# A change to a kernel

A Trainium2 kernel in raw Bass. Each change is traced through the code before it is run; then its result is given, and at the end why.

## The inputs

From the reference program:

~~~python
kernel_name = 'mk_adaln_ffn_d1_seqx_r2_4d28c3'
~~~

The reference program's inputs, by name, type and shape:

~~~text
x: float32 [8, 512, 2048]
itok_B_1_7: int32 [8]
L0_cond_weight: float32 [2048, 2048]
L0_cond_bias: float32 [2048]
L0_cond_lora_a_weights: float32 [8, 16, 2048]
L0_cond_lora_b_weights: float32 [8, 2048, 16]
L0_cond_scaling_factors: float32 [8]
L0_ffn_codes: int32 [2048, 2048]
L0_ffn_absmax: float32 [65536]
L0_ffn_bias: float32 [2048]
~~~

## The kernel

This version passes the check below. Parts that the changes do not touch are left out, as marked.

~~~python
import numpy as np
import concourse.bass as bass
from concourse import mybir
from contextlib import ExitStack
def adaln_ffn_kernel(
    nc: bass.Bass,
    x: bass.AP,
    itok: bass.AP,
    weight: bass.AP,
    bias1: bass.AP,
    lora_a: bass.AP,
    lora_b: bass.AP,
    scaling: bass.AP,
    codes: bass.AP,
    absmax: bass.AP,
    bias2: bass.AP,
    identity: bass.AP,
    rank_of: bass.AP,
    adapter_of: bass.AP,
    restack: bass.AP,
    out: bass.AP,
):
    F32, F32R = mybir.dt.float32, mybir.dt.float32r
    I32, I16, BF16 = mybir.dt.int32, mybir.dt.int16, mybir.dt.bfloat16
    ALU, ACT = mybir.AluOpType, mybir.ActivationFunctionType
    P = 128
    NB, S, D = x.shape
    KT = D // P
    NA, R = lora_a.shape[0], lora_a.shape[1]
    QBLOCK = 64
    NQ = D // QBLOCK
    HI, LO = 0, 1
# ... lines 33 to 36 left out
    ZERO_CODE = 7
    STEP = 14
    LADDER = STEP << 7
    def rung(k):
        return float(np.float32(NF4[k])) * 2.0 ** (127 - STEP * abs(k - ZERO_CODE))
    CHUNKS = [256, 256, 384, 384, 384, 384]
    assert sum(CHUNKS) == D and CHUNKS[0] == 2 * P
    NCH = len(CHUNKS)
    LAST = NCH - 1
    O0 = [D - sum(CHUNKS[:c + 1]) for c in range(NCH)]
    OT = [n // P for n in CHUNKS]
    WQ_COLS = max(CHUNKS)
    QD = 512
    NJ = D // QD
    UT = KT // NJ
    DT = QD // P
    PIECE0 = [NJ * sum(OT[:c]) for c in range(NCH + 1)]
    TILES = KT + 1
    G = TILES * NCH
    STEPS = KT + 2
    BUF0 = [[NJ * sum(1 for cc in range(c) if OT[cc] > u) for u in range(3)] for c in range(NCH + 1)]
    DEQ_OPS = 13
    BLOCKS = 2 * NJ
    NST = 4
    HALVES, HO = 2, D // 2
    COL = [D - (h + 1) * HO for h in range(HALVES)]
    NO = HO // 512
    ACC = 2 * NO
    PT = 256
    PAIRS = NB * S // PT
    K_LORA = 3 * R + 4
    TURN = {t: ([2 * (t - 4), 2 * (t - 4) + 1] if t < 8 else [t]) for t in range(4, KT)}
    LOW_STEPS = range(1, 1 + KT // 2)
    RESTACK_STEP, LORA_STEP = 11, 14
    PLACE = [8, 9, 10, 11, 0, 1, 2, 3, 4, 5, 12, 13, 14, 15, 6, 7]
    XG = 2
    LOADED = KT // XG
    MAKE, LOAD = "make", "load"
    FIRST_SLOTS = {KT - 4: [0, 1, 2], KT - 3: [3, 4, 5], KT - 2: [6, 7, 8], KT - 1: [9, 10, 11],
                   KT: [12, 13, 14], KT + 1: [15]}
    b_cols = nc.dram_tensor("b_cols", [D, NA * R], F32).ap()
    wt_d = nc.dram_tensor("wt_d", [KT, P, D], F32).ap()
    a_sel_d = nc.dram_tensor("a_sel_d", [NB, P, KT * 2 * R], F32).ap()
    g_d = [nc.dram_tensor(f"g_d{i}", [NB * R, D], F32).ap() for i in range(2)]
    bt_d = [nc.dram_tensor(f"bt_d{i}", [2, D], F32).ap() for i in range(2)]
    xt_d = nc.dram_tensor("xt_d", [P, PAIRS, KT, PT], F32).ap()
    low_d = nc.dram_tensor("low_d", [PAIRS, K_LORA, PT], F32).ap()
    ctx = ExitStack()
    with ctx:
        sem = lambda name: ctx.enter_context(nc.semaphore(name))
        base = (nc.sbuf_base + 31) // 32 * 32
        KB = 1024
        def at(name, kb, shape, dt):
            return nc.alloc_sbuf_tensor_at(name, shape, dt, offset=base + int(kb * KB))
# ... lines 91 to 103 left out
        absm = at("absm", 190, [P, D // P, NQ], F32)
        sel = at("sel", 198, [P, NB, R], F32)
        sel_s = at("sel_s", 198.5, [P, NB, R], F32)
        b1_nat = at("b1_nat", 199, [P, KT], F32)
        b1_hl = at("b1_hl", 199.0625, [P, KT, 2], F32R)
        rank_c = at("rank_c", 199.25, [P, R], F32)
        adapt_c = at("adapt_c", 199.3125, [P, 1], F32)
        scale_c = at("scale_c", 199.34375, [P, 1], F32)
        ids_i = at("ids_i", 199.375, [P, NB], I32)
        ids_f = at("ids_f", 199.40625, [P, NB], F32)
        ids_w = at("ids_w", 199.4375, [P, NB], F32)
        hit = at("hit", 199.46875, [P, NB], F32)
        bias_l = at("bias_l", 199.5, [P, 1], F32)
        bias_h = at("bias_h", 199.53125, [P, 1], F32)
        a_nat = at("a_nat", 48, [P, D], F32)
        a_sel = at("a_sel", 56, [P, NB, KT, 2, R], F32)
        x_nat = [at(f"x_nat{i}", 176 * i, [P, 2, D], F32) for i in range(2)]
        x_t = at("x_t", 16, [P, KT, 2, PT], F32R)
        wt = at("wt", 48, [P, KT, 2, HO], F32R)
# ... lines 123 to 127 left out
        ident = at("ident", 206, [P, P], F32)
        rst = at("rst", 206.5, [2 * R, 3 * R], F32)
        ps = [ctx.enter_context(nc.psum_tensor(f"ps{i}", [P, 512], F32)) for i in range(8)]
        acc1, tr1, a_ps, g_ps = ps[0:2], ps[2:5], ps[5:7], ps[7]
        block_ps = [ps[0], ps[1], ps[6], ps[7]]
        tr_first = ps[4:7]
        acc2, rst_ps, tr2, low_ps = ps[0:4], ps[4], ps[5:7], ps[7]
        s_const = sem("const_loaded")
        s_small = sem("small_loaded")
        s_a_nat = sem("a_nat_loaded")
        s_bcols = sem("b_cols_stored")
        s_sel = sem("sel_chain")
        s_a_mm = sem("a_selected")
        s_a_hi = sem("a_hi_done")
        s_a_lo = sem("a_lo_done")
        s_a_st = sem("a_sel_stored")
        s_b1hi = sem("b1_hi_done")
        s_b1 = sem("b1_split")
        s_absm = sem("absmax_loaded")
# ... lines 147 to 193 left out
        def piece_at(c, j, u, ahead):
            u += ahead
            while c < NCH and u >= OT[c]:
                u -= OT[c]
                if isinstance(j, int) and j == NJ - 1:
                    c, j = c + 1, 0
                else:
                    j = j + 1
            return (c, j, u) if c < NCH else None
        def number(c, j, u):
            return PIECE0[c] + u + j * OT[c]
        def wqt_part(c, hl, j, u):
            t = wq_t[c % 2]
            return t[:, hl, bass.ds(j * DT, DT), u * P:(u + 1) * P]
        def groups(eng, c, step):
            first = BLOCKS // UT if c == 0 else 0
            with eng.Fori(first, NJ - 1) as j:
                for u in range(UT):
                    step(j, u)
            for u in range(UT):
                step(NJ - 1, u)
        def piece_of_step(c, j, u):
            if c == 0:
                return (1, 2 * j - NJ + u // 2, u % 2)
            return (c + 1, j, u) if c + 1 < NCH and u < OT[c + 1] else None
        @block.sync
        def _(sp):
            def load_codes(c, j, u):
                sp.wait_ge(s_ladder, number(c, j, u) + 1)
                row = O0[c] + u * P
                sp.dma_start(code_t[u][:, :], codes[row:row + P, bass.ds(j * QD, QD)]).then_inc(s_code[u], 16)
            def load_tile(c, s_static, s, src):
                g0 = TILES * c + s_static
                g = TILES * c + s
                sp.wait_ge(s_wlo, 2 * g + 2)
                dst = w_nat[g0 % 2][:, :, :]
                if src.shape[1] != KT:
                    dst = dst.rearrange("p k i -> p (k i)").rearrange("p (t i) -> p t i", t=src.shape[1])
                sp.dma_start(dst, src).then_inc(s_w[g0 % 2], 16)
            def w_src(s):
                return weight.rearrange("(t p) i -> p t i", p=P)[:, :, bass.ds(s * P, P)]
            def block_src(s):
                q, half = divmod(s, 2)
                return weight.rearrange("(t p) i -> p t i", p=P)[:, q * DT:(q + 1) * DT,
                                                                 half * UT * P:(half + 1) * UT * P]
            b_src = b_cols.rearrange("(t p) r -> p t r", p=P)
            def store_wt(c, u, s):
                sp.wait_ge(s_evac1, 2 + STEPS * c + s + 1)
                n = CHUNKS[c]
                dst = wt_d.rearrange("k p o -> p k o")[:, bass.ds(s, 1), O0[c]:O0[c] + n].rearrange(
                    "p k o -> p (k o)")
                sp.dma_start(dst, wt_st[u % NST][:, 0:n]).then_inc(s_wtst[u % NST], 16)
            def store_g(c):
                sp.wait_ge(s_ghi, c + 1)
                sp.wait_ge(s_bthi, c + 1)
                sp.wait_ge(s_glo, 2 * (c + 1))
                cols = slice(O0[c], O0[c] + CHUNKS[c])
                for hl in (HI, LO):
                    sp.dma_start(g_d[hl][:, cols], g_hl[hl][:, 0:CHUNKS[c]]).then_inc(s_gst, 16)
                    sp.dma_start(bt_d[hl][:, cols], bt_hl[hl][:, 0:CHUNKS[c]]).then_inc(s_gst, 16)
            def store_slot(pp, j):
                sp.wait_ge(s_xraw, pp * KT + j + 1)
                dst = xt_d[:, bass.ds(pp, 1), j, :].rearrange("p n t -> p (n t)")
                sp.dma_start(dst, x_st[j % 2][:, :]).then_inc(s_xst[j % 2], 16)
            x_p = x.rearrange("b (q u p) d -> p (b q) u d", u=2, p=P)
            o_p = out.rearrange("b (q u p) d -> p (b q) u d", u=2, p=P)
            def load_a(b):
                src = a_sel_d.rearrange("b p f -> p b f")[:, bass.ds(b, 1), :].rearrange("p b f -> p (b f)")
                sp.dma_start(a_b[:, :, :].rearrange("p k r -> p (k r)").bitcast(F32), src).then_inc(s_ab, 16)
            def load_g(h, b):
                cols = slice(COL[h], COL[h] + HO)
                for row, hl in ((0, HI), (R, LO), (2 * R, HI)):
                    sp.dma_start(g_b[row:row + R, :].bitcast(F32), g_d[hl][bass.ds(b * R, R), cols]
                                 ).then_inc(s_gb, 16)
                for hl in (HI, LO):
                    row = 3 * R + 2 * hl
                    sp.dma_start(g_b[row:row + 2, :].bitcast(F32), bt_d[hl][:, cols]).then_inc(s_gb, 16)
            def load_x(par, pp, upper):
                cols = slice(HO, D) if upper else slice(0, HO)
                src = x_p[:, bass.ds(pp, 1), :, cols].rearrange("p n u d -> p (n u) d")
                sp.dma_start(x_nat[par][:, :, cols], src).then_inc((s_xb if upper else s_xa)[par], 16)
            for q in s_wtst + s_xst + [s_lowst]:
                sp.sem_inc(q, 16)
            load_codes(0, 0, 0)
            load_codes(0, 0, 1)
            load_tile(0, 0, 0, block_src(0))
            sp.dma_start(absm[:, :, :], absmax.rearrange("(t p b) -> p t b", p=P, b=NQ)).then_inc(s_absm, 16)
            load_tile(0, 1, 1, block_src(1))
            sp.dma_start(ids_i[:, :], itok.partition_broadcast(P)).then_inc(s_small, 16)
            sp.dma_start(scale_c[:, :], bass.AP(scaling.tensor, scaling.offset, [[1, NA], [0, R], [1, 1]])
                         ).then_inc(s_small, 16)
            sp.dma_start(b1_nat[:, :], bias1.rearrange("(t p) -> p t", p=P),
                         allow_slow_non_contiguous=True).then_inc(s_small, 16)
            sp.dma_start(rank_c[:, :], rank_of).then_inc(s_const, 16)
            sp.dma_start(adapt_c[:, :], adapter_of).then_inc(s_const, 16)
            sp.dma_start(ident[:, :], identity).then_inc(s_const, 16)
            sp.dma_start(rst[:, :], restack).then_inc(s_const, 16)
            sp.dma_start(a_nat[:, :], lora_a.rearrange("a r i -> (a r) i")).then_inc(s_a_nat, 16)
            for s in range(BLOCKS):
                if s >= 2:
                    load_tile(0, s, s, block_src(s))
                load_codes(*piece_at(0, s // OT[0], s % OT[0], 2))
                if s == 3:
                    for a in range(NA):
                        sp.dma_start(b_cols[:, a * R:(a + 1) * R], lora_b[a]).then_inc(s_bcols, 16)
                if s == 5:
                    sp.wait_ge(s_a_hi, 4)
                    sp.wait_ge(s_a_lo, 4)
                    sp.dma_start(a_sel_d.rearrange("b p f -> p b f"),
                                 a_sel[:, :, :, :, :].rearrange("p b k h r -> p b (k h r)")).then_inc(s_a_st, 16)
            for c in range(NCH):
                def step(j, u):
                    s = j * UT + u
                    static = isinstance(j, int)
                    load_tile(c, u, s, w_src(s))
                    if static and s == 1 and c:
                        store_wt(c - 1, KT - 1, KT - 1)
                    if static and s == 2 and c:
                        store_g(c - 1)
                    if static and s == 2 and c == LAST:
                        sp.wait_ge(s_mm1, STEPS * c)
                        load_x(0, 0, False)
                        load_x(0, 0, True)
                        sp.wait_ge(s_tr1, 2 + PIECE0[NCH])
                        load_x(1, 1, False)
                        load_x(1, 1, True)
                        sp.wait_ge(s_a_st, 16)
                        load_a(0)
                    if not static or s >= 3:
                        if c == 0 and static and s < BLOCKS + 4:
                            ready = {BLOCKS: [], BLOCKS + 1: range(0, UT), BLOCKS + 2: [],
                                     BLOCKS + 3: range(UT, BLOCKS + 1)}[s]
                            for r in ready:
                                store_wt(0, r, r)
                        else:
                            store_wt(c, u + 1, s - 3)
                    piece = piece_of_step(c, j, u)
                    nxt = piece and piece_at(*piece, 2)
                    if nxt:
                        load_codes(*nxt)
                    if c == LAST and static and s >= KT - 1:
                        for t in range(KT - 4, s - 2):
                            for i in FIRST_SLOTS[t]:
                                store_slot(0, i)
# ... lines 338 to 343 left out
                            step(j, u)
                for u in range(UT):
                    step(NJ - 1, u)
                if c == 0:
                    sp.wait_ge(s_bcols, 16 * NA)
                load_tile(c, KT, KT, b_src)
                if c:
# ... lines 351 to 372 left out
            def load_slots(pp, g):
                dst = x_t[:, g * XG:(g + 1) * XG, LO, :].bitcast(F32)
                src = xt_d[:, bass.ds(pp - PAIRS, 1), g * XG:(g + 1) * XG, :]
                sp.dma_start(dst, src.rearrange("p n k t -> p (n k) t")).then_inc(s_xld[g], 16)
            def low_of(pp):
                return low_d.rearrange("n k t -> k n t")[:, bass.ds(pp, 1), :].rearrange("k n t -> k (n t)")
            def store_pair(h, b, w):
                pp = (h * NB + b) * 2 + w
                for u in range(2):
                    sp.wait_ge(s_evac2, ACC * (pp + 1) + NO * (u + 1))
                    dst = o_p[:, bass.ds(2 * b + w, 1), u, COL[h]:COL[h] + HO].rearrange("p n d -> p (n d)")
                    sp.dma_start(dst, x_nat[w][:, u, COL[h]:COL[h] + HO]).then_inc(s_out[w], 16)
# ... lines 385 to 441 left out
        def _(pool):
            def split_lo(c, u, s, half):
                g0, g = TILES * c + u, TILES * c + s
                par, rows = g0 % 2, slice(half * KT // 2, (half + 1) * KT // 2)
                pool.wait_ge(s_whi, 2 * g + half + 1)
                nc.gpsimd.tensor_tensor(w_hl[par][:, LO, rows, :], w_nat[par][:, rows, :],
                                        w_hl[par][:, HI, rows, :].bitcast(F32), ALU.subtract).then_inc(s_wlo, 1)
            pool.sem_inc(s_wlo, 4)
            for c in range(NCH):
                with pool.Fori(0, NJ) as j:
                    for u in range(UT):
                        for half in range(2):
                            split_lo(c, u, j * UT + u, half)
                for half in range(2):
                    split_lo(c, KT, KT, half)
            for h in range(HALVES):
                for t in range(KT):
                    place = PLACE[t]
                    pool.wait_ge(s_wthi, h * KT + t + 1)
                    nc.gpsimd.tensor_tensor(wt[:, place, LO, :], wt[:, place, LO, :].bitcast(F32),
                                            wt[:, place, HI, :].bitcast(F32), ALU.subtract).then_inc(s_wtlo, 1)
        @block.scalar
        def _(act):
            def make_ladders(c, j, u):
                cnt = BUF0[c][u] + j
                act.wait_ge(s_code[u], 16 * (cnt + 1))
                act.wait_ge(s_piece, number(c, j, u) + 1)
                nc.scalar.activation(ladder[u][:, 0, :], code_t[u][:, :], ACT.Relu, bias=bias_l[:, 0:1],
                                     scale=float(LADDER))
                nc.scalar.activation(ladder[u][:, 1, :], code_t[u][:, :], ACT.Relu, bias=bias_h[:, 0:1],
                                     scale=-float(LADDER)).then_inc(s_ladder, 1)
            def piece_hi(c, j, u):
                act.wait_ge(s_tr1, 2 + number(c, j, u) + 1)
                nc.scalar.copy(wqt_part(c, HI, j, u), tr1[u][:, :].rearrange("p (t o) -> p t o", t=DT)
                               ).then_inc(s_qhi, 1)
            def split_hi(g0, g):
                par = g0 % 2
                act.wait_ge(s_w[par], 16 * (g0 // 2 + 1) + 8 * (g - g0))
                for half in range(2):
                    rows = slice(half * KT // 2, (half + 1) * KT // 2)
                    nc.scalar.copy(w_hl[par][:, HI, rows, :], w_nat[par][:, rows, :]).then_inc(s_whi, 1)
            def evacuate(c, u, j, src):
                act.wait_ge(s_wtst[u], 16 * (1 + NJ * c + j))
                nc.scalar.copy(wt_st[u][:, 0:CHUNKS[c]], src).then_inc(s_evac1, 1)
            def load_wt(h, t):
                act.dma_start(wt[:, PLACE[t], LO, :].bitcast(F32), wt_d[t, :, COL[h]:COL[h] + HO]
                              ).then_inc(s_wt[t], 16)
            def wt_hi(h, t):
                act.wait_ge(s_wt[t], 16 * (h + 1))
                nc.scalar.copy(wt[:, PLACE[t], HI, :], wt[:, PLACE[t], LO, :].bitcast(F32)).then_inc(s_wthi, 1)
            def stage_and_hi(j, bank):
                nc.scalar.copy(x_st[j % 2][:, :], bank[:, 0:PT]).then_inc(s_xraw, 1)
                nc.scalar.copy(x_t[:, j, HI, :], bank[:, 0:PT]).then_inc(s_xhi, 1)
            def first_hi(t):
                for j in FIRST_SLOTS.get(t, ()):
                    act.wait_ge(s_tr2, j + 1)
                    act.wait_ge(s_xst[j % 2], 16 * (1 + j // 2))
                    stage_and_hi(j, tr_first[j % 3])
            act.wait_ge(s_sel, 2)
            make_ladders(0, 0, 0)
            make_ladders(0, 0, 1)
            split_hi(0, 0)
            split_hi(1, 1)
            act.wait_ge(s_small, 48)
            nc.scalar.copy(b1_hl[:, :, HI], b1_nat[:, :]).then_inc(s_b1hi, 1)
            def piece_step(c, j, u):
                nxt = piece_at(c, j, u, 2)
                if nxt:
                    make_ladders(*nxt)
                piece_hi(c, j, u)
            for q in range(4):
                act.wait_ge(s_a_mm, q + 1)
                dst = a_sel[:, :, q * 4:(q + 1) * 4, HI, :].bitcast(F32R).rearrange("p b k r -> p k b r")
                nc.scalar.copy(dst, a_ps[q % 2][:, :].rearrange("p (k b r) -> p k b r", k=4, b=NB)
                               ).then_inc(s_a_hi, 1)
            n = CHUNKS[0]
            for u in range(OT[0]):
                piece_step(0, 0, u)
            for q in range(NJ):
                for half in range(2):
                    act.wait_ge(s_mm1, 2 * q + half + 1)
                    split_hi(2 * q + half + 2, 2 * q + half + 2)
                    if q == NJ - 1:
                        for u in range(UT):
                            i = half * UT + u
                            evacuate(0, u, half, block_ps[i // 2][:, i % 2 * n:(i % 2 + 1) * n])
                    else:
                        piece_step(0, q + 1, half)
            act.wait_ge(s_a_st, 16)
            for c in range(NCH):
                n = CHUNKS[c]
                if c == LAST:
                    act.wait_ge(s_piece, 2 + PIECE0[NCH])
                    for q in s_wtst:
                        act.wait_ge(q, 16 * (1 + NJ * (NCH - 2)))
                    load_wt(0, 0)
                    load_wt(0, 1)
                def step(j, u):
                    s = j * UT + u
                    g0, g = TILES * c + u, TILES * c + s
                    act.wait_ge(s_mm1, STEPS * c + s + 1)
                    if not (isinstance(s, int) and g + 2 >= G):
                        split_hi(g0 + 2, g + 2)
                    piece = piece_of_step(c, j, u)
                    if piece:
                        piece_step(*piece)
                    evacuate(c, u, j, acc1[u % 2][:, 0:n])
                    if c == LAST and isinstance(s, int):
                        first_hi(s)
                groups(act, c, step)
                if c == LAST:
                    act.wait_ge(s_wlo, 4 + 2 * G)
                    load_wt(0, 2)
# ... lines 555 to 580 left out
            def slot_hi(pp, j):
                act.wait_ge(s_tr2, pp * KT + j + 1)
                act.wait_ge(s_xst[j % 2], 16 * (1 + pp * KT // 2 + j // 2))
                stage_and_hi(j, tr2[j % 2])
            def loaded_hi(pp, j):
                act.wait_ge(s_xld[j // XG], 16 * (pp - PAIRS + 1))
                nc.scalar.copy(x_t[:, j, HI, :], x_t[:, j, LO, :].bitcast(F32)).then_inc(s_xhi, 1)
            def pair_hi(pp, h, mode, weights=None):
                if h:
                    for j in range(KT):
                        loaded_hi(pp + 1, j)
                    return
                for t in range(KT):
                    if weights == "rest":
                        if t == 2:
                            act.wait_ge(s_gst, 4 * 16 * NCH)
                            load_wt(0, KT - 2)
                            load_wt(0, KT - 1)
# ... lines 599 to 638 left out
        def _(dve):
            count = [0]
            def link(ins):
                count[0] += 1
                ins.then_inc(s_sel, 1)
                dve.wait_ge(s_sel, count[0])
# ... lines 645 to 650 left out
            dve.sem_inc(s_evac2, ACC)
            nc.vector.memset(low_st[:, :].bitcast(F32), 1.0).then_inc(s_lstone, 1)
            link(nc.vector.memset(bias_l[:, :], -float(ZERO_CODE * LADDER)))
            link(nc.vector.memset(bias_h[:, :], float(ZERO_CODE * LADDER)))
            dve.wait_ge(s_small, 48)
            dve.wait_ge(s_const, 64)
            link(nc.vector.tensor_copy(ids_f[:, :], ids_i[:, :]))
            link(nc.vector.tensor_scalar(ids_w[:, :], ids_f[:, :], 0.0, float(NA), ALU.is_lt, ALU.mult))
            link(nc.vector.tensor_tensor(ids_w[:, :], ids_w[:, :], ids_f[:, :], ALU.add))
            link(nc.vector.tensor_scalar(ids_w[:, :], ids_w[:, :], 0.0, float(NA - 1), ALU.max, ALU.min))
            link(nc.vector.tensor_scalar(hit[:, :], ids_w[:, :], adapt_c[:, 0:1], None, ALU.is_equal))
            link(nc.vector.tensor_tensor(sel[:, :, :], hit[:, :].unsqueeze(2).to_broadcast([P, NB, R]),
                                         rank_c[:, :].unsqueeze(1).to_broadcast([P, NB, R]), ALU.mult))
            link(nc.vector.tensor_scalar(sel_s[:, :, :], sel[:, :, :], scale_c[:, 0:1], None, ALU.mult))
            dve.wait_ge(s_b1hi, 1)
            nc.vector.tensor_tensor(b1_hl[:, :, LO], b1_nat[:, :], b1_hl[:, :, HI].bitcast(F32),
                                    ALU.subtract).then_inc(s_b1, 1)
            def dequantise(c, j, u, between=lambda: None):
                n = number(c, j, u)
                up = ladder[u][:, 0, :].bitcast(BF16)
                down = ladder[u][:, 1, :].bitcast(BF16)
                a, b, e, d = (t[:, :] for t in deq)
                V = [float(np.float32(v)) for v in NF4]
                ts, tt, stt = nc.vector.tensor_scalar, nc.vector.tensor_tensor, nc.vector.scalar_tensor_tensor
                def after(k):
                    dve.wait_ge(s_dq, n * DEQ_OPS + k + 1)
                def tell(ins):
                    ins.then_inc(s_dq, 1)
                dve.wait_ge(s_ladder, 2 + n + 1)
                dve.wait_ge(s_piece, 2 + n)
                tell(ts(a, up, rung(14), V[13], ALU.mult, ALU.max))
                tell(ts(b, up, rung(12), V[11], ALU.mult, ALU.max))
                tell(ts(e, down, rung(0), V[1], ALU.mult, ALU.min))
                tell(ts(d, down, rung(2), V[3], ALU.mult, ALU.min))
                after(1)
                tell(stt(a, a, V[15], b, ALU.min, ALU.min))
                after(3)
                tell(tt(e, e, d, ALU.max))
                between()
                after(4)
                tell(ts(b, up, rung(10), V[9], ALU.mult, ALU.max))
                after(5)
                tell(ts(d, down, rung(4), V[5], ALU.mult, ALU.min))
                after(6)
                tell(tt(a, a, b, ALU.min))
                after(7)
                tell(tt(e, e, d, ALU.max))
                after(9)
                tell(stt(e, down, rung(6), e, ALU.mult, ALU.max))
                after(10)
                tell(stt(e, up, rung(8), e, ALU.mult, ALU.add))
                after(11)
                tell(tt(a, a, e, ALU.min))
                after(12)
                dve.wait_ge(s_tr1, n + 1)
                tt(wq_nat[u][:, :].rearrange("p (q e) -> p q e", e=QBLOCK),
                   a.rearrange("p (q e) -> p q e", e=QBLOCK),
                   absm[:, O0[c] // P + u, bass.ds(j * (QD // QBLOCK), QD // QBLOCK)].unsqueeze(2)
                   .to_broadcast([P, QD // QBLOCK, QBLOCK]), ALU.mult).then_inc(s_piece, 1)
            def piece_lo(c, j, u):
                dve.wait_ge(s_qhi, number(c, j, u) + 1)
                hi = wqt_part(c, HI, j, u)
                nc.vector.tensor_tensor(wqt_part(c, LO, j, u), tr1[u][:, :].rearrange("p (t o) -> p t o", t=DT),
                                        hi.bitcast(F32), ALU.subtract).then_inc(s_qlo, 1)
            def piece_step(c, j, u):
                nxt = piece_at(c, j, u, 1)
                if nxt:
                    dequantise(*nxt, lambda: piece_lo(c, j, u))
                else:
                    piece_lo(c, j, u)
            dve.wait_ge(s_absm, 16)
            dequantise(0, 0, 0)
            for q in range(4):
                dve.wait_ge(s_a_hi, q + 1)
                nc.vector.tensor_tensor(a_sel[:, :, q * 4:(q + 1) * 4, LO, :].rearrange("p b k r -> p k b r"),
                                        a_ps[q % 2][:, :].rearrange("p (k b r) -> p k b r", k=4, b=NB),
                                        a_sel[:, :, q * 4:(q + 1) * 4, HI, :].rearrange("p b k r -> p k b r"),
                                        ALU.subtract).then_inc(s_a_lo, 1)
            for j in range(NJ):
                for u in range(OT[0]):
                    piece_step(0, j, u)
            def slot_lo(pp, j, bank):
                dve.wait_ge(s_xhi, pp * KT + j + 1)
                nc.vector.tensor_tensor(x_t[:, j, LO, :], bank[:, 0:PT], x_t[:, j, HI, :].bitcast(F32),
                                        ALU.subtract).then_inc(s_xlo, 1)
            def first_lo(t):
                for j in FIRST_SLOTS.get(t, ()):
                    slot_lo(0, j, tr_first[j % 3])
            for c in range(NCH):
                n = CHUNKS[c]
                def step(j, u):
                    piece = piece_of_step(c, j, u)
                    if piece:
                        piece_step(*piece)
                if c < LAST:
                    groups(dve, c, step)
                else:
                    for t in range(KT + 1):
                        first_lo(t)
                dve.wait_ge(s_bias2, 16 * (c + 1))
                dve.wait_ge(s_evac1, 2 + STEPS * (c + 1))
# ... lines 752 to 761 left out
            def loaded_lo(pp, j):
                dve.wait_ge(s_xhi, pp * KT + j + 1)
                nc.vector.tensor_tensor(x_t[:, j, LO, :], x_t[:, j, LO, :].bitcast(F32),
                                        x_t[:, j, HI, :].bitcast(F32), ALU.subtract).then_inc(s_xlo, 1)
            def pair_lo(h, b, w, mode):
                pp = (h * NB + b) * 2 + w
                for t in range(KT):
                    if h and t == 0:
                        dve.wait_ge(s_xa[w], 16 * (NB + b + 1))
                    if t == KT - 1:
                        for k in range(ACC):
                            u, q = divmod(k, NO)
                            dve.wait_ge(s_acc, ACC * pp + k + 1)
                            res = x_nat[w][:, u, COL[h] + q * 512:COL[h] + (q + 1) * 512]
                            nc.vector.tensor_tensor(res, acc2[k][:, :], res, ALU.add).then_inc(s_evac2, 1)
                    if t == RESTACK_STEP and h == 0:
                        dve.wait_ge(s_lsthi, pp + 1)
                        rows = slice(2 * R, 3 * R)
                        nc.vector.tensor_tensor(low_st[rows, :], rst_ps[rows, 0:PT],
                                                low_st[rows, :].bitcast(F32), ALU.subtract).then_inc(s_lst, 1)
                    if mode == MAKE:
                        for j in TURN.get(t, ()):
                            slot_lo(pp + 1, j, tr2[j % 2])
                    if mode == LOAD and 3 <= t:
                        loaded_lo(pp + 1, t - 3)
                if mode == LOAD:
                    for j in range(KT - 3, KT):
                        loaded_lo(pp + 1, j)
# ... lines 790 to 798 left out
            pair_lo(1, NB - 1, 1, None)
        @block.tensor
        def _(pe):
            pe.wait_ge(s_a_nat, 16)
            pe.wait_ge(s_const, 64)
            pe.wait_ge(s_sel, 9)
            for q in range(4):
                if q >= 2:
                    pe.wait_ge(s_a_lo, q - 1)
                for t in range(4):
                    i = 4 * q + t
                    last = nc.tensor.matmul(a_ps[q % 2][:, t * P:(t + 1) * P], a_nat[:, i * P:(i + 1) * P],
                                            sel[:, :, :].rearrange("p b r -> p (b r)"), start=True, stop=True)
                last.then_inc(s_a_mm, 1)
            def transpose_piece(c, j, u):
                n = number(c, j, u)
                pe.wait_ge(s_piece, 2 + n + 1)
                pe.wait_ge(s_qlo, n + 1)
                for t in range(DT):
                    last = nc.tensor.transpose(tr1[u][:, t * P:(t + 1) * P], wq_nat[u][:, t * P:(t + 1) * P],
                                               ident[:, :])
                last.then_inc(s_tr1, 1)
            def three(out_ap, hi_t, lo_t, hi_m, lo_m, first, last, **kw):
                nc.tensor.matmul(out_ap, hi_t, hi_m, start=first, stop=False, **kw)
                nc.tensor.matmul(out_ap, hi_t, lo_m, start=False, stop=False, **kw)
                return nc.tensor.matmul(out_ap, lo_t, hi_m, start=False, stop=last, **kw)
            def transpose_slot(pp, w, j, bank):
                for u in range(2):
                    last = nc.tensor.transpose(bank[:, u * P:(u + 1) * P], x_nat[w][:, u, j * P:(j + 1) * P],
                                               ident[:, :])
                last.then_inc(s_tr2, 1)
            def first_slots(t):
                for j in FIRST_SLOTS.get(t, ()):
                    if j == 0:
                        pe.wait_ge(s_xa[0], 16)
                        pe.wait_ge(s_xb[0], 16)
                    if j >= 3:
                        pe.wait_ge(s_xlo, j)
                    transpose_slot(0, 0, j, tr_first[j % 3])
            n = CHUNKS[0]
            for s in range(BLOCKS):
# ... lines 840 to 842 left out
                        transpose_piece(0, 0, u)
                if half == 0:
                    pe.wait_ge(s_qlo, 2 + OT[0] * (q + 1))
                if s == 0:
                    pe.wait_ge(s_a_lo, 4)
                pe.wait_ge(s_wlo, 4 + 2 * (s + 1))
                t = w_hl[s % 2]
                for u in range(UT):
# ... lines 851 to 862 left out
            for c in range(NCH):
# ... lines 864 to 866 left out
                def tile_products(u, s):
                    par = (TILES * c + u) % 2
                    pe.wait_ge(s_wlo, 4 + 2 * (TILES * c + s) + 2)
                    pe.wait_ge(s_evac1, STEPS * c + s + 1)
                    t = w_hl[par]
                    for k in range(KT):
                        last = three(acc1[u % 2][:, 0:n], t[:, HI, k, :], t[:, LO, k, :],
                                     wq[:, HI, k, 0:n], wq[:, LO, k, 0:n], k == 0, k == KT - 1)
                    last.then_inc(s_mm1, 1)
                def step(j, u):
                    tile_products(u, j * UT + u)
                    piece = piece_of_step(c, j, u)
                    if piece:
                        transpose_piece(*piece)
                    if c == LAST and isinstance(j, int):
                        first_slots(j * UT + u)
                if c == LAST:
                    groups(pe, c, step)
                else:
                    with pe.Fori(BLOCKS // UT if c == 0 else 0, NJ) as j:
                        for u in range(UT):
# ... lines 888 to 892 left out
                for k in range(KT):
                    nc.tensor.matmul(acc1[1][0:2, 0:n], b1_hl[:, k, :], wq[:, HI, k, 0:n],
                                     start=(k == 0), stop=False)
                    last = nc.tensor.matmul(acc1[1][0:2, 0:n], b1_hl[:, k, :], wq[:, LO, k, 0:n],
                                            start=False, stop=(k == KT - 1))
                last.then_inc(s_mm1, 1)
                if c == LAST:
                    first_slots(KT + 1)
                pe.wait_ge(s_evac1, 2 + STEPS * c + KT + 1)
                if c:
                    pe.wait_ge(s_glo, 2 * c)
                nc.tensor.matmul(g_ps[:, 0:n], sel_s[:, :, :].rearrange("p b r -> p (b r)"), v_sb[:, 0:n],
                                 start=True, stop=True).then_inc(s_gmm, 1)
            pe.wait_ge(s_evac1, 2 + STEPS * NCH)
            def pair_products(h, b, w, mode):
# ... lines 908 to 967 left out
_INS = ['x', 'itok_B_1_7', 'L0_cond_weight', 'L0_cond_bias', 'L0_cond_lora_a_weights', 'L0_cond_lora_b_weights',
        'L0_cond_scaling_factors', 'L0_ffn_codes', 'L0_ffn_absmax', 'L0_ffn_bias']
def kernel(**inputs):
# ... lines 971 to 982 left out
    for name in _INS + list(consts):
        a = np.ascontiguousarray(inputs[name] if name in _INS else consts[name])
        arrays[f"in_{name}_dram"] = a
        args.append(nc.dram_tensor(f"in_{name}_dram", a.shape, mybir.dt.from_np(a.dtype), kind="ExternalInput").ap())
    shape = tuple(inputs['x'].shape)
    args.append(nc.dram_tensor("out_0_dram", shape, mybir.dt.float32, kind="ExternalOutput").ap())
# ... lines 989 to 992 left out
~~~

## The check

Each version is built for the chip and then run in the instruction-level simulator with its race detector on. The run must end, and the outputs must be finite and agree with the reference within bounds. A version can fail by a data race, a semaphore race, a deadlock, NaN or inf, wrong values, a read of memory that it has not written, or a refusal by the build. The simulator fills memory that was never written with NaN and refuses most reads of bytes that still belong to an earlier tile.

## Change 1, to the kernel above

~~~diff
--- before.py
+++ after.py
@@ -114,9 +114,10 @@
         ids_w = at("ids_w", 199.4375, [P, NB], F32)
         hit = at("hit", 199.46875, [P, NB], F32)
         bias_l = at("bias_l", 199.5, [P, 1], F32)
+        warm = at("warm", 199.5625, [P, 1], F32)
         bias_h = at("bias_h", 199.53125, [P, 1], F32)
-        a_nat = at("a_nat", 48, [P, D], F32)
-        a_sel = at("a_sel", 56, [P, NB, KT, 2, R], F32)
+        a_nat = at("a_nat", 40, [P, D], F32)
+        a_sel = at("a_sel", 24, [P, NB, KT, 2, R], F32)
         x_nat = [at(f"x_nat{i}", 176 * i, [P, 2, D], F32) for i in range(2)]
         x_t = at("x_t", 16, [P, KT, 2, PT], F32R)
         wt = at("wt", 48, [P, KT, 2, HO], F32R)
@@ -128,7 +129,7 @@
         ident = at("ident", 206, [P, P], F32)
         rst = at("rst", 206.5, [2 * R, 3 * R], F32)
         ps = [ctx.enter_context(nc.psum_tensor(f"ps{i}", [P, 512], F32)) for i in range(8)]
-        acc1, tr1, a_ps, g_ps = ps[0:2], ps[2:5], ps[5:7], ps[7]
+        acc1, tr1, a_ps, g_ps = ps[0:2], ps[2:5], ps[2:6], ps[7]
         block_ps = [ps[0], ps[1], ps[6], ps[7]]
         tr_first = ps[4:7]
         acc2, rst_ps, tr2, low_ps = ps[0:4], ps[4], ps[5:7], ps[7]
@@ -205,11 +206,13 @@
         def wqt_part(c, hl, j, u):
             t = wq_t[c % 2]
             return t[:, hl, bass.ds(j * DT, DT), u * P:(u + 1) * P]
-        def groups(eng, c, step):
+        def groups(eng, c, step, select_a):
             first = BLOCKS // UT if c == 0 else 0
             with eng.Fori(first, NJ - 1) as j:
                 for u in range(UT):
                     step(j, u)
+            if c == LAST:
+                select_a()
             for u in range(UT):
                 step(NJ - 1, u)
         def piece_of_step(c, j, u):
@@ -276,8 +279,9 @@
                 sp.sem_inc(q, 16)
             load_codes(0, 0, 0)
             load_codes(0, 0, 1)
+            sp.dma_start(absm[:, :, :], absmax.rearrange("(t p b) -> p t b", p=P, b=NQ)).then_inc(s_absm, 16)
             load_tile(0, 0, 0, block_src(0))
-            sp.dma_start(absm[:, :, :], absmax.rearrange("(t p b) -> p t b", p=P, b=NQ)).then_inc(s_absm, 16)
+            load_codes(*piece_at(0, 0, 0, 2))
             load_tile(0, 1, 1, block_src(1))
             sp.dma_start(ids_i[:, :], itok.partition_broadcast(P)).then_inc(s_small, 16)
             sp.dma_start(scale_c[:, :], bass.AP(scaling.tensor, scaling.offset, [[1, NA], [0, R], [1, 1]])
@@ -288,19 +292,14 @@
             sp.dma_start(adapt_c[:, :], adapter_of).then_inc(s_const, 16)
             sp.dma_start(ident[:, :], identity).then_inc(s_const, 16)
             sp.dma_start(rst[:, :], restack).then_inc(s_const, 16)
-            sp.dma_start(a_nat[:, :], lora_a.rearrange("a r i -> (a r) i")).then_inc(s_a_nat, 16)
             for s in range(BLOCKS):
                 if s >= 2:
                     load_tile(0, s, s, block_src(s))
-                load_codes(*piece_at(0, s // OT[0], s % OT[0], 2))
+                if s:
+                    load_codes(*piece_at(0, s // OT[0], s % OT[0], 2))
                 if s == 3:
                     for a in range(NA):
                         sp.dma_start(b_cols[:, a * R:(a + 1) * R], lora_b[a]).then_inc(s_bcols, 16)
-                if s == 5:
-                    sp.wait_ge(s_a_hi, 4)
-                    sp.wait_ge(s_a_lo, 4)
-                    sp.dma_start(a_sel_d.rearrange("b p f -> p b f"),
-                                 a_sel[:, :, :, :, :].rearrange("p b k h r -> p b (k h r)")).then_inc(s_a_st, 16)
             for c in range(NCH):
                 def step(j, u):
                     s = j * UT + u
@@ -312,13 +311,12 @@
                         store_g(c - 1)
                     if static and s == 2 and c == LAST:
                         sp.wait_ge(s_mm1, STEPS * c)
+                        sp.dma_start(a_nat[:, :], lora_a.rearrange("a r i -> (a r) i")).then_inc(s_a_nat, 16)
                         load_x(0, 0, False)
                         load_x(0, 0, True)
                         sp.wait_ge(s_tr1, 2 + PIECE0[NCH])
                         load_x(1, 1, False)
                         load_x(1, 1, True)
-                        sp.wait_ge(s_a_st, 16)
-                        load_a(0)
                     if not static or s >= 3:
                         if c == 0 and static and s < BLOCKS + 4:
                             ready = {BLOCKS: [], BLOCKS + 1: range(0, UT), BLOCKS + 2: [],
@@ -331,6 +329,14 @@
                     nxt = piece and piece_at(*piece, 2)
                     if nxt:
                         load_codes(*nxt)
+                    if c == LAST and static and s == KT - UT:
+                        sp.wait_ge(s_a_hi, 4)
+                        sp.wait_ge(s_a_lo, 4)
+                        sp.dma_start(a_sel_d.rearrange("b p f -> p b f"),
+                                     a_sel[:, :, :, :, :].rearrange("p b k h r -> p b (k h r)")).then_inc(s_a_st, 16)
+                    if c == LAST and static and s == KT - 2:
+                        sp.wait_ge(s_a_st, 16)
+                        load_a(0)
                     if c == LAST and static and s >= KT - 1:
                         for t in range(KT - 4, s - 2):
                             for i in FIRST_SLOTS[t]:
@@ -474,12 +480,14 @@
                 act.wait_ge(s_tr1, 2 + number(c, j, u) + 1)
                 nc.scalar.copy(wqt_part(c, HI, j, u), tr1[u][:, :].rearrange("p (t o) -> p t o", t=DT)
                                ).then_inc(s_qhi, 1)
-            def split_hi(g0, g):
+            def split_hi(g0, g, between=lambda: None):
                 par = g0 % 2
                 act.wait_ge(s_w[par], 16 * (g0 // 2 + 1) + 8 * (g - g0))
                 for half in range(2):
                     rows = slice(half * KT // 2, (half + 1) * KT // 2)
                     nc.scalar.copy(w_hl[par][:, HI, rows, :], w_nat[par][:, rows, :]).then_inc(s_whi, 1)
+                    if half == 0:
+                        between()
             def evacuate(c, u, j, src):
                 act.wait_ge(s_wtst[u], 16 * (1 + NJ * c + j))
                 nc.scalar.copy(wt_st[u][:, 0:CHUNKS[c]], src).then_inc(s_evac1, 1)
@@ -493,41 +501,47 @@
                 nc.scalar.copy(x_st[j % 2][:, :], bank[:, 0:PT]).then_inc(s_xraw, 1)
                 nc.scalar.copy(x_t[:, j, HI, :], bank[:, 0:PT]).then_inc(s_xhi, 1)
             def first_hi(t):
+                if t == KT - 3:
+                    act.wait_ge(s_a_st, 16)
                 for j in FIRST_SLOTS.get(t, ()):
                     act.wait_ge(s_tr2, j + 1)
                     act.wait_ge(s_xst[j % 2], 16 * (1 + j // 2))
                     stage_and_hi(j, tr_first[j % 3])
             act.wait_ge(s_sel, 2)
+            nc.scalar.activation(warm[:, :], bias_l[:, :], ACT.Relu)
             make_ladders(0, 0, 0)
             make_ladders(0, 0, 1)
             split_hi(0, 0)
             split_hi(1, 1)
             act.wait_ge(s_small, 48)
             nc.scalar.copy(b1_hl[:, :, HI], b1_nat[:, :]).then_inc(s_b1hi, 1)
-            def piece_step(c, j, u):
+            def piece_ladders(c, j, u):
                 nxt = piece_at(c, j, u, 2)
                 if nxt:
                     make_ladders(*nxt)
+            def piece_step(c, j, u):
+                piece_ladders(c, j, u)
                 piece_hi(c, j, u)
-            for q in range(4):
-                act.wait_ge(s_a_mm, q + 1)
-                dst = a_sel[:, :, q * 4:(q + 1) * 4, HI, :].bitcast(F32R).rearrange("p b k r -> p k b r")
-                nc.scalar.copy(dst, a_ps[q % 2][:, :].rearrange("p (k b r) -> p k b r", k=4, b=NB)
-                               ).then_inc(s_a_hi, 1)
+            def select_a():
+                for q in range(4):
+                    act.wait_ge(s_a_mm, q + 1)
+                    dst = a_sel[:, :, q * 4:(q + 1) * 4, HI, :].bitcast(F32R).rearrange("p b k r -> p k b r")
+                    nc.scalar.copy(dst, a_ps[q][:, :].rearrange("p (k b r) -> p k b r", k=4, b=NB)
+                                   ).then_inc(s_a_hi, 1)
             n = CHUNKS[0]
             for u in range(OT[0]):
                 piece_step(0, 0, u)
             for q in range(NJ):
                 for half in range(2):
                     act.wait_ge(s_mm1, 2 * q + half + 1)
-                    split_hi(2 * q + half + 2, 2 * q + half + 2)
+                    split_hi(2 * q + half + 2, 2 * q + half + 2,
+                             lambda: q + 1 < NJ and piece_hi(0, q + 1, half))
                     if q == NJ - 1:
                         for u in range(UT):
                             i = half * UT + u
                             evacuate(0, u, half, block_ps[i // 2][:, i % 2 * n:(i % 2 + 1) * n])
                     else:
-                        piece_step(0, q + 1, half)
-            act.wait_ge(s_a_st, 16)
+                        piece_ladders(0, q + 1, half)
             for c in range(NCH):
                 n = CHUNKS[c]
                 if c == LAST:
@@ -540,15 +554,15 @@
                     s = j * UT + u
                     g0, g = TILES * c + u, TILES * c + s
                     act.wait_ge(s_mm1, STEPS * c + s + 1)
+                    piece = piece_of_step(c, j, u)
                     if not (isinstance(s, int) and g + 2 >= G):
-                        split_hi(g0 + 2, g + 2)
-                    piece = piece_of_step(c, j, u)
+                        split_hi(g0 + 2, g + 2, lambda: piece and piece_hi(*piece))
                     if piece:
-                        piece_step(*piece)
+                        piece_ladders(*piece)
                     evacuate(c, u, j, acc1[u % 2][:, 0:n])
                     if c == LAST and isinstance(s, int):
                         first_hi(s)
-                groups(act, c, step)
+                groups(act, c, step, select_a)
                 if c == LAST:
                     act.wait_ge(s_wlo, 4 + 2 * G)
                     load_wt(0, 2)
@@ -592,7 +606,7 @@
                     return
                 for t in range(KT):
                     if weights == "rest":
-                        if t == 2:
+                        if t == 9:
                             act.wait_ge(s_gst, 4 * 16 * NCH)
                             load_wt(0, KT - 2)
                             load_wt(0, KT - 1)
@@ -652,19 +666,6 @@
             nc.vector.memset(low_st[:, :].bitcast(F32), 1.0).then_inc(s_lstone, 1)
             link(nc.vector.memset(bias_l[:, :], -float(ZERO_CODE * LADDER)))
             link(nc.vector.memset(bias_h[:, :], float(ZERO_CODE * LADDER)))
-            dve.wait_ge(s_small, 48)
-            dve.wait_ge(s_const, 64)
-            link(nc.vector.tensor_copy(ids_f[:, :], ids_i[:, :]))
-            link(nc.vector.tensor_scalar(ids_w[:, :], ids_f[:, :], 0.0, float(NA), ALU.is_lt, ALU.mult))
-            link(nc.vector.tensor_tensor(ids_w[:, :], ids_w[:, :], ids_f[:, :], ALU.add))
-            link(nc.vector.tensor_scalar(ids_w[:, :], ids_w[:, :], 0.0, float(NA - 1), ALU.max, ALU.min))
-            link(nc.vector.tensor_scalar(hit[:, :], ids_w[:, :], adapt_c[:, 0:1], None, ALU.is_equal))
-            link(nc.vector.tensor_tensor(sel[:, :, :], hit[:, :].unsqueeze(2).to_broadcast([P, NB, R]),
-                                         rank_c[:, :].unsqueeze(1).to_broadcast([P, NB, R]), ALU.mult))
-            link(nc.vector.tensor_scalar(sel_s[:, :, :], sel[:, :, :], scale_c[:, 0:1], None, ALU.mult))
-            dve.wait_ge(s_b1hi, 1)
-            nc.vector.tensor_tensor(b1_hl[:, :, LO], b1_nat[:, :], b1_hl[:, :, HI].bitcast(F32),
-                                    ALU.subtract).then_inc(s_b1, 1)
             def dequantise(c, j, u, between=lambda: None):
                 n = number(c, j, u)
                 up = ladder[u][:, 0, :].bitcast(BF16)
@@ -686,11 +687,11 @@
                 tell(stt(a, a, V[15], b, ALU.min, ALU.min))
                 after(3)
                 tell(tt(e, e, d, ALU.max))
-                between()
                 after(4)
                 tell(ts(b, up, rung(10), V[9], ALU.mult, ALU.max))
                 after(5)
                 tell(ts(d, down, rung(4), V[5], ALU.mult, ALU.min))
+                between()
                 after(6)
                 tell(tt(a, a, b, ALU.min))
                 after(7)
@@ -720,12 +721,26 @@
                     piece_lo(c, j, u)
             dve.wait_ge(s_absm, 16)
             dequantise(0, 0, 0)
-            for q in range(4):
-                dve.wait_ge(s_a_hi, q + 1)
-                nc.vector.tensor_tensor(a_sel[:, :, q * 4:(q + 1) * 4, LO, :].rearrange("p b k r -> p k b r"),
-                                        a_ps[q % 2][:, :].rearrange("p (k b r) -> p k b r", k=4, b=NB),
-                                        a_sel[:, :, q * 4:(q + 1) * 4, HI, :].rearrange("p b k r -> p k b r"),
-                                        ALU.subtract).then_inc(s_a_lo, 1)
+            dve.wait_ge(s_small, 48)
+            dve.wait_ge(s_const, 64)
+            link(nc.vector.tensor_copy(ids_f[:, :], ids_i[:, :]))
+            link(nc.vector.tensor_scalar(ids_w[:, :], ids_f[:, :], 0.0, float(NA), ALU.is_lt, ALU.mult))
+            link(nc.vector.tensor_tensor(ids_w[:, :], ids_w[:, :], ids_f[:, :], ALU.add))
+            link(nc.vector.tensor_scalar(ids_w[:, :], ids_w[:, :], 0.0, float(NA - 1), ALU.max, ALU.min))
+            link(nc.vector.tensor_scalar(hit[:, :], ids_w[:, :], adapt_c[:, 0:1], None, ALU.is_equal))
+            link(nc.vector.tensor_tensor(sel[:, :, :], hit[:, :].unsqueeze(2).to_broadcast([P, NB, R]),
+                                         rank_c[:, :].unsqueeze(1).to_broadcast([P, NB, R]), ALU.mult))
+            link(nc.vector.tensor_scalar(sel_s[:, :, :], sel[:, :, :], scale_c[:, 0:1], None, ALU.mult))
+            dve.wait_ge(s_b1hi, 1)
+            nc.vector.tensor_tensor(b1_hl[:, :, LO], b1_nat[:, :], b1_hl[:, :, HI].bitcast(F32),
+                                    ALU.subtract).then_inc(s_b1, 1)
+            def select_a():
+                for q in range(4):
+                    dve.wait_ge(s_a_hi, q + 1)
+                    nc.vector.tensor_tensor(a_sel[:, :, q * 4:(q + 1) * 4, LO, :].rearrange("p b k r -> p k b r"),
+                                            a_ps[q][:, :].rearrange("p (k b r) -> p k b r", k=4, b=NB),
+                                            a_sel[:, :, q * 4:(q + 1) * 4, HI, :].rearrange("p b k r -> p k b r"),
+                                            ALU.subtract).then_inc(s_a_lo, 1)
             for j in range(NJ):
                 for u in range(OT[0]):
                     piece_step(0, j, u)
@@ -743,8 +758,9 @@
                     if piece:
                         piece_step(*piece)
                 if c < LAST:
-                    groups(dve, c, step)
+                    groups(dve, c, step, select_a)
                 else:
+                    select_a()
                     for t in range(KT + 1):
                         first_lo(t)
                 dve.wait_ge(s_bias2, 16 * (c + 1))
@@ -799,17 +815,15 @@
             pair_lo(1, NB - 1, 1, None)
         @block.tensor
         def _(pe):
-            pe.wait_ge(s_a_nat, 16)
+            def select_a():
+                pe.wait_ge(s_a_nat, 16)
+                for q in range(4):
+                    for t in range(4):
+                        i = 4 * q + t
+                        last = nc.tensor.matmul(a_ps[q][:, t * P:(t + 1) * P], a_nat[:, i * P:(i + 1) * P],
+                                                sel[:, :, :].rearrange("p b r -> p (b r)"), start=True, stop=True)
+                    last.then_inc(s_a_mm, 1)
             pe.wait_ge(s_const, 64)
-            pe.wait_ge(s_sel, 9)
-            for q in range(4):
-                if q >= 2:
-                    pe.wait_ge(s_a_lo, q - 1)
-                for t in range(4):
-                    i = 4 * q + t
-                    last = nc.tensor.matmul(a_ps[q % 2][:, t * P:(t + 1) * P], a_nat[:, i * P:(i + 1) * P],
-                                            sel[:, :, :].rearrange("p b r -> p (b r)"), start=True, stop=True)
-                last.then_inc(s_a_mm, 1)
             def transpose_piece(c, j, u):
                 n = number(c, j, u)
                 pe.wait_ge(s_piece, 2 + n + 1)
@@ -832,6 +846,7 @@
                     if j == 0:
                         pe.wait_ge(s_xa[0], 16)
                         pe.wait_ge(s_xb[0], 16)
+                        pe.wait_ge(s_a_lo, 4)
                     if j >= 3:
                         pe.wait_ge(s_xlo, j)
                     transpose_slot(0, 0, j, tr_first[j % 3])
@@ -843,8 +858,6 @@
                         transpose_piece(0, 0, u)
                 if half == 0:
                     pe.wait_ge(s_qlo, 2 + OT[0] * (q + 1))
-                if s == 0:
-                    pe.wait_ge(s_a_lo, 4)
                 pe.wait_ge(s_wlo, 4 + 2 * (s + 1))
                 t = w_hl[s % 2]
                 for u in range(UT):
@@ -881,7 +894,7 @@
                     if c == LAST and isinstance(j, int):
                         first_slots(j * UT + u)
                 if c == LAST:
-                    groups(pe, c, step)
+                    groups(pe, c, step, select_a)
                 else:
                     with pe.Fori(BLOCKS // UT if c == 0 else 0, NJ) as j:
                         for u in range(UT):
@@ -898,6 +911,8 @@
                 last.then_inc(s_mm1, 1)
                 if c == LAST:
                     first_slots(KT + 1)
+                if c == 0:
+                    pe.wait_ge(s_sel, 9)
                 pe.wait_ge(s_evac1, 2 + STEPS * c + KT + 1)
                 if c:
                     pe.wait_ge(s_glo, 2 * c)
~~~

### Trace

1. The hunks, in order.
 - Allocation: new `warm` at 199.5625; `a_nat` moves 48 → 40, `a_sel` moves 56 → 24.
 - PSUM: `a_ps` goes from `ps[5:7]` to `ps[2:6]`.
 - `groups` gains `select_a`, called when `c == LAST` between the Fori and the last four steps.
 - SP prologue: `absm` first, codes of piece 2 before tile 1, the `a_nat` load and `a_sel` store removed (`s_a_nat`, `s_a_hi`, `s_a_lo`, `s_a_st`).
 - SP chunk loop at LAST: `a_nat` load at s == 2, `a_sel` store at s == 12, `load_a(0)` at s == 14.
 - ACT: `between` in `split_hi`, `first_hi` wait on `s_a_st`, warm activation, `piece_step` divided, `select_a` as a function, weights at t == 9.
 - DVE: the id chain comes after the first dequantise, `between()` moves three ops later, `select_a` runs at LAST.
 - PE: `select_a` runs at LAST, `s_a_lo` is awaited at slot 0, `s_sel >= 9` before the first `g_ps` product.

2. Sizes. `sum(CHUNKS)` = 2048, so D = 2048, KT = 16, NJ = 4, UT = 4, TILES = 17, STEPS = 18, LAST = 5, G = 102. `a_nat` is 8 KiB, 40 to 48. The four t of a quarter fill 512 columns, so NB*R = 128, and `a_sel` is 128*16*2*4 B = 16 KiB, 24 to 40. `x_t` is 32 KiB, 16 to 48, 2 KiB a slot. Thus `a_sel` covers slots 4 to 11 and `a_nat` slots 12 to 15.

3. Can `x_t` slots overwrite `a_sel` before it is stored? `FIRST_SLOTS` gives slots 0, 1, 2 at t = 12 and 3, 4, 5 at t = 13. ACT has `if t == KT - 3: act.wait_ge(s_a_st, 16)`, at t = 13, ahead of slot 4. DVE's low half follows `s_xhi`. The store's full 16 means its reads have finished. `a_nat` is last read by the products behind `s_a_mm`, which the `s_a_hi` chain covers. Protected by that wait.

4. Can the `a_nat` load at 40 hit live chunk weights? It follows `sp.wait_ge(s_mm1, STEPS * c)` = 90, which is all products of chunks 0 to 4 that read the chunk weights. Lines 91 to 103 with the `wq_t` offsets are left out. Already in the passing code, `x_nat[0]` at 0 is loaded at this point.

5. PSUM: `a_ps[0:3]` is `tr1`, `a_ps[2:4]` is `tr_first[0:2]`. At LAST `piece_of_step` returns None, as `c + 1 < NCH` is false, so no transposes into `tr1` remain. Chunk 5's products use pieces whose readers have to finish first; the PE wait for this lies in lines 864 to 866, left out. For `tr_first`, `first_slots` has `pe.wait_ge(s_a_lo, 4)` at j == 0. DVE's fourth subtract itself waits `s_a_hi` 4, so ACT's reads of ps4 and ps5 are over too. That side is ordered.

6. Prologue on SP: `piece_at(0, 0, 0, 2)` is (0, 1, 0), number 2, so the wait is `s_ladder >= 3`. Elsewhere DVE waits `s_ladder, 2 + n + 1`, showing an offset of 2, so only ladder 0 is needed. ACT makes ladder 0 from the codes loaded first and bias memsets counted by `s_sel` 2. Tile 1 comes after it, and ACT splits tile 1 only after both ladders. No cycle. The loop then skips this load at s = 0 through `if s:`, so it is issued once.

7. The `warm` activation reads `bias_l` after `s_sel >= 2`, and `warm` is never read. Its 4 bytes start 32 B past `bias_h`. Lines 123 to 127 might hold neighbours and are left out.

8. DVE prologue: the id chain now follows `dequantise(0, 0, 0)`, which needs `absm` and ladder 0 only. `s_b1hi` comes from ACT after its split of tile 1, whose own wait is for SP's load of that tile, covered in step 6. `link` still counts to 9, and PE waits 9 before reading `sel_s`. `select_a` on PE is later still, so `sel` is written. `between()` after the eighth op touches `tr1` and `wq_t`, not the `deq` temporaries. Fine.

9. ACT `between`: `piece_hi` now sits between the two halves of the split of tile g+2. It waits for PE's transpose after the products of step s; PE's next products use tile s+1, already split. The ladder two pieces ahead moves later, while the piece being transposed had its ladder earlier. No loop appears here.

10. Now the position of `select_a` against SP, at LAST. SP's last group is `for u in range(UT): step(NJ - 1, u)`, so s = 12, 13, 14, 15. Step 12 begins with `load_tile(c, u, s, w_src(s))` for tile 85+12 = 97. It then does `store_wt(5, 1, 9)`, and reaches `if c == LAST and static and s == KT - UT:` with `sp.wait_ge(s_a_hi, 4)`. Tile 98 (s = 13) is issued only by the next step.

11. What must ACT do before raising `s_a_hi`? `groups(act, c, step, select_a)` runs j = 0, 1, 2, that is s = 0 to 11, then `select_a`. In the Fori `s` is not an int, so each step calls `split_hi(g0 + 2, g + 2, ...)`. At s = 11, u = 3: g0 = 88, g = 96, so the call is for tile 98. Its first line is `act.wait_ge(s_w[par], 16 * (g0 // 2 + 1) + 8 * (g - g0))` with g0 = 90, g = 98: 16*46 + 8*8 = 800, parity 0.

12. Is 800 reachable without SP's step 13? `s_w[0]` gets 16 for each even tile. Tiles 0 to 96 even are 49 loads, 784. The fiftieth is tile 98. The numbering checks at the start: blocks load tiles 0 to 7, chunk 0 continues at 8, each chunk ends with `load_tile(c, KT, KT, b_src)`, and G = 102 agrees. No other printed line raises `s_w`, and the passing code's counts allow no spare 16.

13. Could `s_a_hi` be raised another way? The only printed increment is in ACT's `select_a`. An initial offset would have let the former `a_q` waits `s_a_hi, q + 1` pass early on DVE, so none is credible. PE can run its `select_a` after its s = 11 products, since `a_nat` is loaded, but that gives only `s_a_mm`. Hence SP waits for ACT's `select_a`, ACT waits for tile 98, and tile 98 is behind SP's wait. The instructions of each engine's stream are taken in order, and the semaphore wait sits on the issuing sequencer, as the Trainium skill's DMA page states. The cycle closes on every schedule.

14. Remaining places: `load_a(0)` at s = 14 and `first_hi` at t = 13 both come after the blocked point. The t == 9 move of the weight loads is reached later and depends partly on left-out lines.

15. Weighing: the buffer and bank moves are ordered by the printed waits, with two left-out spots unresolved. The certain fault is the three-link cycle at chunk 5: SP at s = 12 on `s_a_hi >= 4`, ACT at s = 11 on `s_w[0] >= 800`, the load of tile 98 behind SP. The forecast is a hang.

Verdict before the run: it deadlocks (chance of passing: 4 in 100).

### Result

The version deadlocked.

~~~text
DeadlockException: Deadlock detected!
simulate(): machine quiescent with 33 timeline(s) still parked — deadlock:
  core 0 I-1142: parked on SemWait { wait: SyncWait { sync_type: semaphore, id: 106, ant_name: Some("a_hi_done"), wait_mode: sem_ge_imm, wait_value: Some(4), wait_reg: None }, receive_overhead_ns: 0 }
  core 0 I-2403: parked on SemWait { wait: SyncWait { sync_type: semaphore, id: 123, ant_name: Some("w_hi_done"), wait_mode: sem_ge_reg, wait_value: None, wait_reg: Some("Pool_tmp_2400") }, receive_overhead_ns: 35 }
  core 0 I-3448: parked on SemWait { wait: SyncWait { sync_type: semaphore, id: 121, ant_name: Some("w_loaded0"), wait_mode: sem_ge_reg, wait_value: None, wait_reg: Some("Activation_tmp_3445") }, receive_overhead_ns: 8 }
  core 0 I-6178: parked on SemWait { wait: SyncWait { sync_type: semaphore, id: 106, ant_name: Some("a_hi_done"), wait_mode: sem_ge_imm, wait_value: Some(1), wait_reg: None }, receive_overhead_ns: 7 }
[cut]
~~~

## Trying a fix

Steps 10 to 13 found it: I-1142 is SP's `a_hi_done` wait for 4, I-3448 ACT's `w_loaded0` wait for tile 98, I-6178 DVE's first `s_a_hi` wait, I-2403 Pool's wait behind ACT. The rest is cut. The repair must issue tile 98 before SP's wait.

~~~diff
--- before.py
+++ after.py
@@ -330,5 +330,5 @@
                     if nxt:
                         load_codes(*nxt)
-                    if c == LAST and static and s == KT - UT:
+                    if c == LAST and static and s == KT - UT + 1:
                         sp.wait_ge(s_a_hi, 4)
                         sp.wait_ge(s_a_lo, 4)
~~~

SP's step 13 issues tile 98 and then `store_wt` for s = 10, which ACT evacuates before `select_a`. ACT's s = 11 evacuation needs the store of s = 7, issued at SP's s = 10. So `s_a_hi` and `s_a_lo` can reach 4. The store still precedes `load_a(0)` at s = 14 and the slot stores at s = 15; no count changes. Left-out lines and the move to t == 9, not reached by the failed run, remain the risk. Chance of passing: 84 in 100.

The patched version passed the check.

The pass confirms that the wait at s = 13 ends the cycle and that no further failure lay behind it in the simulator; the patched version was not run on a chip. The message gives the value of ACT's wait only as a register. That the wait is for tile 98 is read from the code: 98 is the first even tile that SP had not issued at its wait. The patch is a cure with no added wait: the `a_sel` store is issued one step later, still before `load_a(0)`. The change's other hunks stay but were not tested alone, and the left-out lines that the forecast named gave no failure.

## Why change 1 failed

An engine may wait for another's signal only after it has issued everything of its own which that engine needs before signalling, directly or through other engines. The reason is order: a wait holds back every later instruction of its engine's stream. In the first kernel SP's wait stood at block 5, while ACT's copies followed only the splits of tiles 0 and 1, loaded before the block loop. A chip would hang too (not run): the Trainium skill's debugging page lists unsatisfiable semaphore waits among causes of hangs.

The trace in hindsight. The forecast was right, by the right cause. Steps 10 to 13 decided it, and their numbers recount correctly.

Step 1 has false details, without effect. It says that `absm` comes first in SP's prologue; it comes after the first two `load_codes`, ahead of tile 0. It also says "`between()` moves three ops later". It passes two ops, the `ts` into `b` and the `ts` into `d`, from after the sixth to after the eighth, as step 8 itself counts.

Steps 4, 5 and 7 left doubts on left-out lines: the chunk weights under `a_nat` at 40 to 48, PE's wait before chunk 5, and neighbours of `warm`. The patched version keeps those placements and passed, so the check found nothing there; that settles nothing about a chip. The trace named no second fault, and the run showed none.

To carry over. When a block is moved into a pipelined loop and one engine waits there for a signal from another, list what the signalling engine needs first, look-ahead tiles and needs through other engines included, and check that the waiting engine has issued its own part of that before its wait.
